# A change to a kernel

A Trainium2 kernel in raw Bass. Each change is traced through the code before it is run; then its result is given, and at the end why.

## The inputs

The reference program's inputs, by name, type and shape:

~~~text
x: float32 [1250, 512]
src: int32 [20000]
dst: int32 [20000]
edge_attr_4: float32 [20000, 4]
edge_attr_8: float32 [20000, 8]
L0_gnn_Wq: float32 [512, 512]
L0_gnn_Wk: float32 [512, 512]
L0_gnn_Wv: float32 [512, 512]
L0_gnn_Wo: float32 [512, 512]
L0_gnn_ln1_g: float32 [512]
L0_gnn_ln1_b: float32 [512]
L0_gnn_ln2_g: float32 [512]
L0_gnn_ln2_b: float32 [512]
L0_gnn_W1: float32 [512, 256]
L0_gnn_b1: float32 [256]
L0_gnn_W2: float32 [256, 512]
L0_gnn_b2: float32 [512]
L0_ffn_gate_w: float32 [8, 512]
L0_ffn_gate_b: float32 [8]
L0_ffn_w1: float32 [8, 512, 2048]
L0_ffn_b1: float32 [8, 2048]
L0_ffn_w2: float32 [8, 2048, 512]
L0_ffn_b2: float32 [8, 512]
L1_gnn_W_up0: float32 [128, 128]
L1_gnn_W_up1: float32 [128, 128]
L1_gnn_W_mlp1: float32 [8, 64]
L1_gnn_W_mlp2: float32 [64, 64]
L1_gnn_W_mlp3: float32 [64, 64]
L1_gnn_W_mlp4: float32 [64, 512]
L1_gnn_W_out0: float32 [256, 128]
L1_gnn_W_out1: float32 [256, 128]
L1_ffn_Wr_sp: float32 [512, 8]
L1_ffn_br_sp: float32 [8]
L1_ffn_Wr_fq: float32 [512, 8]
L1_ffn_br_fq: float32 [8]
L1_ffn_Ws1: float32 [512, 256]
L1_ffn_bs1: float32 [256]
L1_ffn_Ws2: float32 [256, 512]
L1_ffn_bs2: float32 [512]
L1_ffn_W1_sp: float32 [8, 512, 256]
L1_ffn_b1_sp: float32 [8, 256]
L1_ffn_W2_sp: float32 [8, 256, 512]
L1_ffn_b2_sp: float32 [8, 512]
L1_ffn_W1_fq: float32 [8, 512, 256]
L1_ffn_b1_fq: float32 [8, 256]
L1_ffn_W2_fq: float32 [8, 256, 512]
L1_ffn_b2_fq: float32 [8, 512]
~~~

## The kernel

This version passes the check below. Parts that the changes do not touch are left out, as marked.

~~~python
import math
from contextlib import ExitStack
import concourse.bass as bass
from concourse import mybir
F32 = mybir.dt.float32
F16 = mybir.dt.float16
F32R = mybir.dt.float32r
I32 = mybir.dt.int32
U32 = mybir.dt.uint32
ALU = mybir.AluOpType
ACT = mybir.ActivationFunctionType
X_AXIS = mybir.AxisListType.X
NODES, DIM, EDGES = 1250, 512, 20000
P = 125
TILES = NODES // P
KC = DIM // 128
HEADS, DK = 8, 64
LANES, EPP = 128, 2
HALFB, BLOCKS, REGIONS, REGION, CRING = 64, 2 * TILES, 4, 1024, 8
EMAIN = EDGES // LANES
ETAIL = EDGES - EMAIN * LANES
ECOLS = EMAIN + 1
FILLS = 4
BATCH = 16
GROUP = LANES * EPP
GROUPS = (EDGES + BLOCKS * (GROUP - 1)) // GROUP
GROUPS += GROUPS % 2
ETILES = GROUPS * EPP
SLOTS = ETILES * LANES
QUADS = -(-GROUPS // 4)
EHID = 64
ECHUNKS = -(-ETILES // 8)
REC = 16
EPS = 1e-5
CHUNKS = [(0, 512), (512, 512), (1024, NODES - 1024)]
EXPERTS = 8
CAP0 = int(1.2 * NODES / EXPERTS)
ROWS0 = CAP0 + 1
SPLIT = 32
HALF0 = ROWS0 // 2
HALF0_PARTS = ((0, HALF0 // 16 * 16), (HALF0 // 16 * 16, HALF0))
TILE_PARTS = ((0, P // 8 * 8), (P // 8 * 8, P))
HID0 = 2048
MC0 = HID0 // 128
FF1 = 256
TT1 = (NODES + EXPERTS * (LANES - 1)) // LANES
TT1 += TT1 % 2
ROWS1 = TT1 * LANES
BANKS = ("sp", "fq")
SILU_2MOM = 1.679177
MUL = 128
class Chain:
    def __init__(self, engine, done):
        self.engine, self.done, self.n = engine, done, 0
    def __call__(self, instruction):
        instruction.then_inc(self.done, 1)
        self.n += 1
        self.engine.wait_ge(self.done, self.n)
def gnn_moe_gnn_moe(nc, I, out):
    top = ExitStack()
    used = {}
    def fresh(name):
        used[name] = used.get(name, 0) + 1
        return name if used[name] == 1 else f"{name}_{used[name]}"
# ... lines 65 to 83 left out
    rec_dram = dram("rec_dram", (SLOTS, REC))
    h3_dram = dram("h3_dram", (128, 512 * ECHUNKS))
# ... lines 86 to 91 left out
    with top:
# ... lines 93 to 97 left out
        before = sb("before", [128, 128])
        earlier = sb("earlier", [128, 128])
# ... lines 100 to 105 left out
        def front(KT, V):
            with ExitStack() as st:
# ... lines 108 to 116 left out
                done, moved, upper_moved, v_moved = sems_in(st)(
# ... lines 118 to 121 left out
                pos, recs = sb("pos", [LANES, ECOLS], I32), sb("recs", [LANES, ECOLS, REC])
# ... lines 123 to 127 left out
                rows, base, grp = sb("rows", [LANES, BLOCKS]), sb("base", [LANES, BLOCKS]), sb("grp", [LANES, BLOCKS])
# ... lines 129 to 131 left out
                fill = sb("fill", [LANES, ETILES // FILLS, REC])
# ... lines 133 to 136 left out
                W = [sb(f"Wqkv{i}", [128, KC, DIM]) for i in range(3)]
                ps = pb("ps", [128, 8, 512])
                TOTALS = (6, 7)
                jobs = [(which, j, c0, cn) for which in range(2) for j in range(KC) for c0, cn in CHUNKS]
                jobs += [(2, t, 0, DIM) for t in range(TILES)]
# ... lines 142 to 146 left out
                with nc.Block() as block:
                    @block.sync
                    def _(sp):
# ... lines 150 to 156 left out
                        part = ETILES // FILLS
# ... lines 158 to 165 left out
                        for i, name in enumerate(("L0_gnn_Wq", "L0_gnn_Wk", "L0_gnn_Wv")):
                            sp.dma_start(W[i][:], I[name].rearrange("(k p) n -> p k n", p=128)).then_inc(w_in[i], 16)
# ... lines 168 to 174 left out
                    def _(pool):
# ... lines 176 to 196 left out
                        for c in range(ECOLS):
                            for part, (c0, c1) in enumerate(EDGE_PARTS):
# ... lines 199 to 201 left out
                            batch = c // BATCH
                            if c % BATCH == 0 and batch >= 2:
                                pool.wait_ge(scattered[batch % 2], 16 * BATCH * (batch // 2))
                            pool.indirect_dma_start(
                                out=rec_dram, out_offset=bass.IndirectOffsetOnAxis(ap=pos[0:rows_of, c:c + 1], axis=0),
                                in_=recs[0:rows_of, c, :], in_offset=None).then_inc(scattered[batch % 2], 16)
                        for b in range(2):
                            mine = sum(1 for c in range(ECOLS) if c // BATCH % 2 == b)
                            pool.wait_ge(scattered[b], 16 * mine)
                    @block.vector
                    def _(dve):
# ... lines 213 to 229 left out
                        nc.vector.tensor_copy(rows[:], cum[:, :, ECOLS - 1]).then_inc(rows_ready, 1)
# ... lines 231 to 241 left out
                        for c0, c1 in EDGE_PARTS:
                            mine, wide = slice(c0, c1), [LANES, BLOCKS, c1 - c0]
# ... lines 244 to 249 left out
                            step(nc.vector.scalar_tensor_tensor(out=pos[:, mine], in0=slotI[:, mine], scalar=float(ETILES),
# ... lines 251 to 284 left out
                        step(nc.vector.tensor_scalar(endI[:], grp[:], float(EPP), float(CRING), ALU.mult, ALU.add))
                        for m in range(KC * len(CHUNKS)):
                            n = KC * len(CHUNKS) + m
                            _, j, c0, cn = jobs[n]
                            dve.wait_ge(upper_moved, 2 * (m + 1))
                            for half in range(2):
                                mine, others = slice(DK * half, DK * (half + 1)), slice(DK * (1 - half), DK * (2 - half))
# ... lines 292 to 295 left out
                    def _(pe):
                        pe.wait_ge(consts, 2)
                        pe.wait_ge(rows_ready, 1)
                        nc.tensor.matmul(ps[:, TOTALS[0], 0:BLOCKS], before[:], rows[:], start=True, stop=True)
                        nc.tensor.matmul(ps[:, TOTALS[1], 0:BLOCKS], ones[:], rows[:], start=True, stop=True).then_inc(totals, 1)
# ... lines 301 to 309 left out
                        for n, (which, j, c0, cn) in enumerate(jobs):
# ... lines 311 to 316 left out
                            for k in range(KC):
                                if which < 2:
                                    last = nc.tensor.matmul(ps[:, n % 8, 0:cn], W[which][:, k, 128 * j:128 * (j + 1)],
                                                            HT[:, k, c0:c0 + cn], start=k == 0, stop=k == KC - 1)
                                else:
                                    last = nc.tensor.matmul(ps[:P, n % 8, :], HT[:, k, P * j:P * (j + 1)],
                                                            W[2][:, k, :], start=k == 0, stop=k == KC - 1)
                            last.then_inc(done, 1)
                    @block.scalar
                    def _(act):
# ... lines 327 to 336 left out
                        for n, (which, j, c0, cn) in enumerate(jobs):
                            act.wait_ge(done, n + 1)
# ... lines 339 to 343 left out
                            elif which == 1:
                                for half in range(2):
                                    mine = slice(DK * half, DK * (half + 1))
# ... lines 347 to 350 left out
        def layer_norm(src, dst, gain=None, shift=None, add_to=None, turned_to=None, chunks=None, pool_work=None):
            with ExitStack() as st:
# ... lines 353 to 358 left out
                if gain is not None:
                    gainB, shiftB = sb("gainB", [P, DIM]), sb("shiftB", [P, DIM])
                pe_part, act_part = turning(st, dst, turned_to, chunks, applied) if turned_to is not None else (None, None)
                with nc.Block() as block:
                    if pool_work is not None:
                        block.gpsimd(pool_work)
                    if pe_part is not None:
                        block.tensor(pe_part)
                    if gain is not None:
# ... lines 368 to 372 left out
                    def _(dve):
# ... lines 374 to 382 left out
                        if gain is None:
# ... lines 384 to 393 left out
                        if add_to is not None:
# ... lines 395 to 398 left out
                    def _(act):
                        act.wait_ge(stats_done, 1)
                        nc.scalar.activation(root[:], mv[:, :, 1], ACT.Sqrt, bias=tiny[:P, :]).then_inc(root_done, 1)
                        if act_part is not None:
                            act_part(act)
        def turning(stack, src, dst, chunks, ready=None):
# ... lines 405 to 408 left out
            def pe_part(pe):
                for t in range(TILES):
                    if ready is not None:
# ... lines 412 to 424 left out
        def query_tiles(stack):
            sb = tile_in(stack)
            QF = sb("QF", [128, HEADS, P])
            QS = [sb(f"QS{par}", [128, 2, HEADS, 128], F32R) for par in range(2)]
            q_loaded, upper_ready, tiles_scored, tick = sems_in(stack)("q_loaded", "q_upper_ready", "tiles_scored", "query_tick")
            q_split = sems_in(stack)("q_split0", "q_split1")
            def stage(sp, i):
# ... lines 432 to 447 left out
            return QS, tiles_scored, q_split, stage, split
        def count_edges(LA, stage, split):
            HALFN = NODES // 2
            PARTS = [(0, 512), (512, HALFN - 512)]
            AHEAD = CRING // EPP
            with ExitStack() as st:
                sb, pb = tile_in(st), bank_in(st)
                RECS = sb("recs_in", [128, ETILES, REC])
# ... lines 456 to 460 left out
                srcI, parityI = sb("srcI", [128, ETILES], I32), sb("parityI", [128, ETILES], I32)
                halfS, local, key16 = sb("halfS", [128, ETILES]), sb("local", [128, ETILES]), sb("key16", [128, GROUPS, EPP], F16)
# ... lines 463 to 465 left out
                def groups(engine, body):
# ... lines 467 to 471 left out
                with nc.Block() as block:
                    @block.sync
                    def _(sp):
                        sp.dma_start(RECS[:], rec_dram.rearrange("(p c) w -> p c w", p=128)).then_inc(loaded, 16)
                        stage(sp, 0)
# ... lines 477 to 481 left out
                    def _(pool):
# ... lines 483 to 489 left out
                        groups(pool, grant)
                        split(pool, 0, 0)
                    @block.vector
                    def _(dve):
# ... lines 494 to 496 left out
                        nc.vector.tensor_tensor(local[:].rearrange("p (g t) -> p g t", t=EPP),
                                                RECS[:, :, 1].rearrange("p (g t) -> p g t", t=EPP),
                                                low[:].unsqueeze(2).to_broadcast([128, GROUPS, EPP]), ALU.subtract)
# ... lines 500 to 506 left out
                        def one_hots(g, k):
                            n = EPP * g
                            dve.wait_ge(granted, g + 1)
                            dve.sem_inc(tick, 1)
                            dve.wait_ge(counted, n + EPP)
                            nc.vector.tensor_tensor(ohD[:, EPP * k:EPP * (k + 1), :],
                                                    nodes16[:, 0:2 * HALFB].unsqueeze(1).to_broadcast([128, EPP, 2 * HALFB]),
                                                    key16[:, bass.ds(g, 1), :].rearrange("p a t -> p (a t)")
                                                    .unsqueeze(2).to_broadcast([128, EPP, 2 * HALFB]), ALU.is_equal)
                            for t in range(EPP):
                                last = nc.vector.tensor_scalar(ohS[:, EPP * k + t, :], nodes16[:], halfS[:, bass.ds(n + t, 1)],
                                                               None, ALU.is_equal)
                            last.then_inc(hot, 1)
                        groups(dve, one_hots)
                    @block.tensor
                    def _(pe):
                        pe.wait_ge(cleared, 1)
                        pe.sem_inc(counted, CRING)
                        def sums(g, k, regions):
# ... lines 526 to 528 left out
                            for t in range(EPP):
                                slot = EPP * k + t
# ... lines 531 to 533 left out
                            last.then_inc(counted, EPP)
# ... lines 535 to 545 left out
                    def _(act):
                        act.wait_ge(numbered, 1)
                        act.sem_inc(evicted, REGIONS)
                        for b in range(BLOCKS):
                            i, half = b // 2, b % 2
                            rows = HALFB if half == 0 else P - HALFB
                            first = REGION * (b % REGIONS)
                            if b < BLOCKS - 1:
                                end = act.value_load(endI[0:1, b:b + 1], min_val=CRING, max_val=ETILES + CRING)
                                act.wait_ge(counted, end)
                            else:
                                act.wait_ge(counted, ETILES + CRING)
                            for odd in range(2):
                                nc.scalar.activation(LA[HALFB * half:HALFB * half + rows, i, odd:NODES:2],
                                                     ps[HALFB * odd:HALFB * odd + rows, first:first + HALFN], ACT.Ln,
                                                     bias=least[HALFB * odd:HALFB * odd + rows, :], scale=4.0).then_inc(logged, 1)
# ... lines 562 to 565 left out
        def attend(KT, V, LA, T, QS, tiles_scored, q_split, stage, split):
            with ExitStack() as st:
# ... lines 568 to 587 left out
                with nc.Block() as block:
                    @block.sync
                    def _(sp):
                        stage(sp, 1)
                        with sp.Fori(1, TILES // 2) as r:
                            for par in range(2):
                                stage(sp, 2 * r + par)
# ... lines 595 to 761 left out
        def dense(N, probs, best, bestI, sync_work, pool_work):
            wide = [P, TILES, EXPERTS]
            with ExitStack() as st:
# ... lines 765 to 789 left out
                with nc.Block() as block:
                    @block.sync
                    def _(sp):
# ... lines 793 to 804 left out
                        for i, (t0, t1) in enumerate(x_parts):
# ... lines 806 to 808 left out
                    def _(pool):
                        pool_work(pool)
                        pool.wait_ge(b2_in, 16)
                        for t in range(TILES):
# ... lines 813 to 819 left out
                            for i, (t0, t1) in enumerate(x_parts):
# ... lines 821 to 898 left out
                    def _(act):
                        def sqrt(which, t, have, done):
                            act.wait_ge(have, t + 1)
                            nc.scalar.activation(root[:, which, t % 2:t % 2 + 1], mv[:, which, t % 2, 1:2], ACT.Sqrt,
                                                 bias=tiny[:P, :]).then_inc(done, 1)
# ... lines 904 to 949 left out
                    def _(dve):
                        step = Chain(dve, steps)
                        def moments(which, t, src, done):
                            step(nc.vector.bn_stats(st6[:, which, :], src))
                            nc.vector.bn_aggr(mv[:, which, t % 2, :], st6[:, which, :]).then_inc(done, 1)
                        def inverse(which, t, done):
                            dve.wait_ge(done, t + 1)
# ... lines 957 to 1009 left out
                        dve.wait_ge(gated, TILES)
                        step(nc.vector.tensor_tensor(lg[:], gate_ps[:P, 0:TILES * EXPERTS].rearrange("p (t e) -> p t e", t=TILES),
                                                     biasB[:].unsqueeze(1).to_broadcast(wide), ALU.add))
                        step(nc.vector.tensor_reduce(mx[:], lg[:], X_AXIS, ALU.max))
                        nc.vector.tensor_tensor(lg[:], lg[:], mx[:].unsqueeze(2).to_broadcast(wide),
                                                ALU.subtract).then_inc(logits_in, 1)
                        dve.wait_ge(exped, 1)
                        step(nc.vector.tensor_reduce(zs[:], probs[:], X_AXIS, ALU.add))
                        step(nc.vector.reciprocal(zs[:], zs[:]))
                        step(nc.vector.tensor_tensor(probs[:], probs[:], zs[:].unsqueeze(2).to_broadcast(wide), ALU.mult))
                        for t in range(TILES):
                            best_of = nc.vector.max(best[:, t, :], probs[:, t, :])
                        step(best_of)
                        for t in range(TILES):
                            index_of = nc.vector.max_index(bestI[:, t, :], best[:, t, :], probs[:, t, :])
                        step(index_of)
        def edge_inputs(stack):
            sb = tile_in(stack)
            RECS = sb("RECS_mlp", [128, ETILES, REC])
            W1b, W2b, W3b = sb("W1b", [128, 4, 128]), sb("W2b", [128, 128]), sb("W3b", [128, 128])
            blank, loaded = sems_in(stack)("mlp_blank", "mlp_loaded")
            def clear(pool):
                nc.gpsimd.memset(W1b[:], 0.0)
                nc.gpsimd.memset(W2b[:], 0.0)
                nc.gpsimd.memset(W3b[:], 0.0).then_inc(blank, 1)
            def load(sp):
                sp.dma_start(RECS[:], rec_dram.rearrange("(p c) w -> p c w", p=128)).then_inc(loaded, 16)
                sp.wait_ge(blank, 1)
                for tile in range(8):
                    half = tile % 2
                    sp.dma_start(W1b[REC * tile + 8:REC * (tile + 1), tile // 2, EHID * half:EHID * (half + 1)], I["L1_gnn_W_mlp1"]).then_inc(loaded, 16)
                for half in range(2):
                    mine = slice(EHID * half, EHID * (half + 1))
                    sp.dma_start(W2b[mine, mine], I["L1_gnn_W_mlp2"]).then_inc(loaded, 16)
                    sp.dma_start(W3b[mine, mine], I["L1_gnn_W_mlp3"]).then_inc(loaded, 16)
            return (RECS, (W1b, W2b, W3b), loaded, 16 * 13), load, clear
        def edge_layers(stack, inputs, banks):
            RECS, W, loaded, all_loaded = inputs
            sb = tile_in(stack)
            done = sems_in(stack)("layer_done0", "layer_done1")
            out = sems_in(stack)("layer_out0", "layer_out1")
            stored = sems_in(stack)(*[f"hidden_stored{b}" for b in range(4)])
            fT, h1, h2 = sb("fTe", [128, 2, 128]), sb("h1e", [128, 2, 512]), sb("h2e", [128, 2, 512])
            h3 = sb("h3e", [128, 4, 512])
            scales = (1 / math.sqrt(8), SILU_2MOM / math.sqrt(EHID), SILU_2MOM / math.sqrt(EHID))
            def where(step):
                r, rest = divmod(step, 8)
                stage, x = divmod(rest, 2)
                batch = 2 * r + x
                cols = 64 * min(8, ETILES - 8 * batch)
                return r, stage, x, batch, cols
            def on_pe(pe, step):
                r, stage, x, batch, cols = where(step)
                if batch >= ECHUNKS:
                    return
                if step == 0:
                    pe.wait_ge(loaded, all_loaded)
                if 4 * r + stage > 0:
                    pe.wait_ge(out[x], 4 * r + stage)
                if stage == 0:
                    tiles = cols // 64
                    last = nc.tensor.transpose(banks[x][0:REC * tiles, 0:128],
                                               RECS[:, 8 * batch:8 * batch + tiles, :].rearrange("p t w -> p (t w)"), ident[:])
                elif stage == 1:
                    for j in range(cols // 128):
                        used = REC * cols // 64
                        last = nc.tensor.matmul(banks[x][:, 128 * j:128 * (j + 1)], W[0][0:used, j, :], fT[0:used, x, :],
                                                start=True, stop=True)
                else:
                    src = (h1, h2)[stage - 2]
                    last = nc.tensor.matmul(banks[x][:, 0:cols], W[stage - 1][:], src[:, x, 0:cols], start=True, stop=True)
                last.then_inc(done[x], 1)
            def on_act(act, step):
                r, stage, x, batch, cols = where(step)
                if batch >= ECHUNKS:
                    return
                act.wait_ge(done[x], 4 * r + stage + 1)
                if stage == 0:
                    used = REC * cols // 64
                    nc.scalar.activation(fT[0:used, x, :], banks[x][0:used, 0:128], ACT.Copy).then_inc(out[x], 1)
                else:
                    if stage == 3 and batch >= 4:
                        act.wait_ge(stored[batch % 4], 16 * (batch // 4))
                    dst = (h1[:, x, 0:cols], h2[:, x, 0:cols], h3[:, batch % 4, 0:cols])[stage - 1]
                    nc.scalar.activation(dst, banks[x][:, 0:cols], ACT.Silu, scale=scales[stage - 1]).then_inc(out[x], 1)
            def store(sp, batch):
                cols = 64 * min(8, ETILES - 8 * batch)
                sp.wait_ge(out[batch % 2], 4 * (batch // 2) + 4)
                sp.dma_start(h3_dram[:, 512 * batch:512 * batch + cols], h3[:, batch % 4, 0:cols]).then_inc(stored[batch % 4], 16)
            def all_stored(sp):
                for b in range(4):
                    sp.wait_ge(stored[b], 16 * len(range(b, ECHUNKS, 4)))
            return on_pe, on_act, store, all_stored
        def place_choices(N, best, bestI, weight, slot_in, slot_out, sync_work, edges):
            with ExitStack() as st:
                sb, pb = tile_in(st), bank_in(st)
                steps, numbered, w8_ready, turned, first_out, second_out, compared, ranked = sems_in(st)(
                    "place_steps", "nodes_numbered", "w8_ready", "turned", "first_out", "second_out", "compared", "ranked")
                upper_in, lower_in, unit_in, rows_in, owned, own_ready, bases_ready, slot_steps, sent = sems_in(st)(
                    "upper_in", "lower_in", "unit_in", "rows_in", "owned", "own_ready", "bases_ready", "slot_steps", "rows_sent")
                idxF = sb("idxF", [P, TILES, 2])
                oh = sb("oh", [P, 2, TILES, EXPERTS])
                w8, tmp, routed = (sb("w8", [P, TILES, EXPERTS]), sb("tmp", [P, TILES, EXPERTS]),
                                   sb("routed", [P, TILES, EXPERTS]))
                w8T = sb("w8T", [SPLIT + EXPERTS, NODES], F32R)
                ohT = sb("ohT", [SPLIT + EXPERTS, 2, NODES], F32R)
                unit = sb("unit", [SPLIT + EXPERTS, EXPERTS], F32R)
                (zeroed,) = sems_in(st)("zeroed")
                junk, same = sb("junk", [P, 2, NODES]), sb("same", [P, 2, P])
                own = sb("own", [P, TILES, 2])
                parts = sb("parts", [P, TILES, 2, 3])
                rank, keep = sb("rank", [P, TILES, 2]), sb("keep", [P, TILES, 2])
                base, node, nodeF = (sb("base", [P, TILES, 2]), sb("node", [P, TILES, 2], I32),
                                     sb("nodeF", [P, TILES, 2]))
                place, kept = sb("place", [P, TILES, 2]), sb("kept", [P, TILES, 2])
                ps = pb("ps", [128, 2, 2048])
                wide = [P, TILES, EXPERTS]
                OWN = 1280
                layer_pe, layer_act, store_hidden, all_stored = edge_layers(st, edges, [ps[:, x, 1536:2048] for x in range(2)])
                LAYERS = 8 * -(-ECHUNKS // 2)
                FIRST, SECOND = 8, 24
                with nc.Block() as block:
                    @block.sync
                    def _(sp):
                        sync_work(sp)
                        for b in range(ECHUNKS):
# ... lines 1136 to 1163 left out
                    def _(dve):
# ... lines 1165 to 1179 left out
                        for first in (0, SPLIT):
                            rows = slice(first, first + EXPERTS)
                            nc.vector.tensor_copy(unit[rows, :], ident[rows, rows]).then_inc(unit_in, 1)
# ... lines 1183 to 1192 left out
                        for c, copied in enumerate((first_out, second_out)):
# ... lines 1194 to 1259 left out
                    def _(act):
# ... lines 1261 to 1265 left out
                        def by_tile(rows):
                            return rows.rearrange("e (t n) -> e t n", n=P)
# ... lines 1268 to 1301 left out
        def experts0(first):
            with ExitStack() as st:
# ... lines 1304 to 1323 left out
                with nc.Block() as block:
                    def load_rows(sp, e, b):
                        rows = xin0[bass.ds(e * ROWS0, ROWS0), :].rearrange("(c p) d -> p c d", p=HALF0)
                        for p0, p1 in HALF0_PARTS:
                            sp.dma_start(xe[b][p0:p1], rows[p0:p1]).then_inc(x_loaded[b], 16)
# ... lines 1329 to 1357 left out
                    def _(pool):
                        def store(r, b):
                            pool.wait_ge(back_moved, 2 * (2 * r + b + 1) + 2)
                            pool.sem_inc(tick, 1)
                            rows = yout0[bass.ds((2 * r + b) * ROWS0, ROWS0), :].rearrange("(c p) d -> p c d", p=HALF0)
                            pool.dma_start(rows, ye[b][:]).then_inc(stored[b], 16)
# ... lines 1364 to 1467 left out
        def send_rows(stack, picks):
# ... lines 1469 to 1474 left out
            W = sb("Wup", [128, 2, MUL])
# ... lines 1476 to 1481 left out
            jobs = [(t, *pick) for t in range(TILES) for pick in picks]
            per_tile = len(picks)
            def load(sp):
                sp.dma_start(W[:, 0, :], I["L1_gnn_W_up0"]).then_inc(wup_in, 16)
                sp.dma_start(W[:, 1, :], I["L1_gnn_W_up1"]).then_inc(wup_in, 16)
# ... lines 1487 to 1493 left out
            def fetch(pool):
                for n, (t, source, slots, _) in enumerate(jobs):
# ... lines 1496 to 1502 left out
            def on_pe(pe):
# ... lines 1504 to 1511 left out
                def mix(t):
# ... lines 1513 to 1515 left out
                    for q in range(4):
                        last = nc.tensor.matmul(up_ps[:P, MUL * q:MUL * (q + 1)], NT[:, t % 2, q, :], W[:, min(q, 1), :],
# ... lines 1518 to 1550 left out
            def on_dve(dve, between):
                step = Chain(dve, steps)
                for n, (t, _, _, weight) in enumerate(jobs):
# ... lines 1554 to 1568 left out
        def messages(MSG, picks):
            BATCH = 8
            FULL, REST = ETILES // BATCH, ETILES % BATCH
            OHY = 4
            with ExitStack() as st:
                sb, pb = tile_in(st), bank_in(st)
                RECS = sb("RECS", [128, ETILES, REC])
                (recs_loaded,) = sems_in(st)("recs_loaded")
                arrived = sems_in(st)(*[f"rows_arrived{t}" for t in range(BATCH)])
# ... lines 1578 to 1584 left out
                srcI = sb("srcI", [128, ETILES], I32)
                local_dst = sb("local_dst", [128, GROUPS + BATCH // EPP, EPP])
                idx = sb("idx", [128, 2, BATCH], I32)
                rows = sb("rows", [128, BATCH, DIM])
                lane = sb("lane", [128, HALFB])
                oh, ohy = sb("oh", [128, 2, BATCH, HALFB]), sb("ohy", [128, OHY, 4, HALFB])
# ... lines 1591 to 1593 left out
                def rounds(engine, body):
                    with engine.Fori(0, FULL // 2) as r:
                        for par in range(2):
                            body(2 * r + par, par, BATCH)
                    for g in range(FULL // 2 * 2, FULL):
                        body(g, g % 2, BATCH)
                    if REST:
                        body(FULL, FULL % 2, REST)
                with nc.Block() as block:
                    @block.sync
                    def _(sp):
# ... lines 1605 to 1609 left out
                        for c in range(ECHUNKS):
                            if c == 2:
                                store_rows(sp)
                            if c >= 2:
                                sp.wait_ge(weighed, BATCH // 2 * (c - 1))
                            cols = 64 * min(BATCH, ETILES - BATCH * c)
                            sp.dma_start(h3[:, c % 2, 0:cols], h3_dram[:, 512 * c:512 * c + cols]).then_inc(h3_in[c % 2], 16)
                    @block.gpsimd
                    def _(pool):
                        nc.gpsimd.iota(lane[:], pattern=[[1, HALFB]], base=0, channel_multiplier=0,
                                       allow_small_or_imprecise_dtypes=True).then_inc(numbered, 1)
                        pool.sem_inc(products, BATCH)
# ... lines 1622 to 1624 left out
                        def gather(g, par, tiles):
                            nc.gpsimd.tensor_copy(idx[:, par, 0:tiles], srcI[:, bass.ds(BATCH * g, tiles)]).then_inc(idx_ready, 1)
                            pool.wait_ge(idx_ready, g + 2)
                            pool.sem_inc(tick, 1)
                            for t in range(tiles):
                                pool.wait_ge(products, BATCH * g + t + 1)
                                pool.sem_inc(tick, 1)
                                pool.indirect_dma_start(
                                    out=rows[:, t, :], out_offset=None, in_=up_dram,
# ... lines 1634 to 1637 left out
                    def _(pe):
                        def weigh(g, par, pair):
                            if pair == 0:
                                pe.wait_ge(h3_in[par], 16 * (g // 2 + 1) if isinstance(g, int) else 8 * g + 16 - 8 * par)
                            pe.wait_ge(products, BATCH * g + 2 * pair + BATCH - 2)
                            for half in range(2):
                                mine = slice(EHID * half, EHID * (half + 1))
# ... lines 1645 to 1647 left out
                        def sum_tile(t):
                            first, last_of = t % EPP == 0, t % EPP == EPP - 1
                            bank, ohs, pr = t // EPP % 2, ohy[:, t % OHY], prod[:, t % 2]
# ... lines 1651 to 1666 left out
                        def work(g, par, tiles):
                            for t in range(tiles):
                                n = BATCH * g + t
                                if t % 2 == 0:
# ... lines 1671 to 1673 left out
                                    elif tiles == BATCH:
                                        weigh(g + 1, 1 - par, 0)
                                pe.wait_ge(products, n + 1 + BATCH)
                                pe.wait_ge(weighted, n + 1 + BATCH)
                                if t % EPP == 0:
                                    pe.wait_ge(taken, BATCH // EPP * g + t // EPP + 1)
# ... lines 1680 to 1682 left out
                    def _(act):
                        def work(g, par, tiles):
                            act.wait_ge(one_hots, g + 1)
                            act.sem_inc(tick, 1)
                            for t in range(tiles):
                                act.wait_ge(summed, BATCH * g + t + 1 + BATCH - OHY)
                                act.sem_inc(tick, 1)
                                for i in range(4):
                                    last = nc.scalar.activation(ohy[:, t % OHY, i, :], oh[:, par, t, :], ACT.Copy,
                                                                scale=RECS[:, bass.ds(BATCH * g + t, 1), 4 + i])
# ... lines 1693 to 1697 left out
                    def _(dve):
                        def take_sums(g1, bank):
                            block = dve.value_load(blockI[0:1, bass.ds(g1, 1)], min_val=0, max_val=BLOCKS - 1)
                            dve.wait_ge(summed, EPP * g1 + BATCH)
                            dve.wait_ge(taken, g1 + 1)
                            sums = MSG[:, bass.ds(block, 1), :].rearrange("p a n -> p (a n)")
                            nc.vector.tensor_tensor(sums, sums, acc[:, bank, :], ALU.add).then_inc(taken, 1)
                        def mark(batch, par, tiles):
                            wide = [128, tiles, HALFB]
                            dst = local_dst[:, bass.ds(BATCH // EPP * batch, tiles // EPP), :].rearrange("p g t -> p (g t)")
                            nc.vector.tensor_tensor(oh[:, par, 0:tiles], lane[:].unsqueeze(1).to_broadcast(wide),
                                                    dst.unsqueeze(2).to_broadcast(wide), ALU.is_equal).then_inc(one_hots, 1)
                        CLEAR, FIRST = 4, 12
                        nc.vector.memset(MSG[:, 0:FIRST, :], 0.0)
                        nc.vector.memset(acc[:], 0.0)
                        def between(t):
                            if t < (BLOCKS - FIRST) // CLEAR:
                                nc.vector.memset(MSG[:, FIRST + CLEAR * t:FIRST + CLEAR * (t + 1), :], 0.0).then_inc(cleared, 1)
                            elif t == BLOCKS // CLEAR - 1:
                                dve.wait_ge(recs_loaded, 16)
                                nc.vector.tensor_copy(srcI[:], RECS[:, :, 0]).then_inc(idx_ready, 1)
                                nc.vector.memset(local_dst[:, GROUPS:, :], -1.0)
                                nc.vector.tensor_tensor(local_dst[:, 0:GROUPS], RECS[:, :, 1].rearrange("p (g t) -> p g t", t=EPP),
                                                        low[:].unsqueeze(2).to_broadcast([128, GROUPS, EPP]), ALU.subtract
                                                        ).then_inc(local, 1)
                            elif t == BLOCKS // CLEAR:
                                dve.wait_ge(w_loaded, 32)
                                nc.vector.tensor_scalar(W4[:], W4[:], SILU_2MOM / math.sqrt(EHID), None, ALU.mult).then_inc(w_scaled, 1)
                                dve.wait_ge(w_scaled, 1)
                                nc.vector.tensor_scalar(W4[:, 384:512], W4[:, 384:512], 1 / math.sqrt(3), None, ALU.mult
                                                        ).then_inc(w_scaled, 1)
                            elif t == BLOCKS // CLEAR + 1:
                                dve.wait_ge(numbered, 1)
                                dve.wait_ge(local, 1)
                                mark(0, 0, BATCH)
                        mix_on_dve(dve, between)
                        dve.wait_ge(cleared, (BLOCKS - FIRST) // CLEAR)
                        dve.sem_inc(summed, BATCH)
                        dve.sem_inc(weighted, BATCH)
                        dve.sem_inc(taken, 1)
                        def work(g, par, tiles):
                            for t in range(tiles):
                                n = BATCH * g + t
                                dve.wait_ge(summed, n + BATCH - 1)
                                dve.wait_ge(weighed, BATCH // 2 * g + t // 2 + 1)
                                dve.wait_ge(arrived[t], 16 * (g + 1))
                                pr = prod[:, t % 2, :, :]
                                w = w_ps[:, t % 4, :].rearrange("p (b c) -> p b c", c=MUL)
                                s = rows[:, t, :].rearrange("p (b c) -> p b c", c=MUL)
                                nc.vector.tensor_tensor(pr[:, 0:2, :], w[:, 0:2, :], s[:, 0:1, :].to_broadcast([128, 2, MUL]), ALU.mult)
                                nc.vector.tensor_tensor(pr[:, 2:8, :].rearrange("p (a m) c -> p a m c", a=2),
                                                        w[:, 2:4, :].unsqueeze(2).to_broadcast([128, 2, 3, MUL]),
                                                        s[:, 1:4, :].unsqueeze(1).to_broadcast([128, 2, 3, MUL]), ALU.mult
                                                        ).then_inc(products, 1)
                                if t == 0 and tiles == BATCH:
                                    dve.wait_ge(weighted, BATCH * g + BATCH)
                                    if isinstance(g, int) and g + 1 == FULL:
                                        mark(g + 1, 1 - par, REST)
                                    else:
                                        mark(g + 1, 1 - par, BATCH)
                                if t % 2 == 1:
                                    take_sums(BATCH // EPP * g + t // 2, (t // 2 + 1) % 2)
                        rounds(dve, work)
                        take_sums(GROUPS, (GROUPS - 1) % 2)
        def tail(MSG, N, top_of, slots, expertI, load_bank, load_biases):
            BOTH = 2 * EXPERTS
            parts = ((0, 4), (4, 8), (8, TILES))
            wide = [P, 2 * TILES, EXPERTS]
            with ExitStack() as st:
                sb, pb = tile_in(st), bank_in(st)
                wout_in, wg_in, ws1_in, ws2_in, bs2_in = sems_in(st)("wout_in", "wg_in", "ws1_in", "ws2_in", "bs2_in")
                bias_turned, bias_ready = sems_in(st)("bias_turned", "bias_ready")
                turned_m, moved_m, mixed, added, stats_done, root_done, steps, scaled = sems_in(st)(
                    "sums_turned", "sums_moved", "mixed", "added", "ln_stats", "ln_root", "ln_steps", "ln_scaled")
                normed, turned_n, moved_n, gated, gated_out, logits_done, shifted_x = sems_in(st)(
                    "normed", "rows_turned", "rows_moved", "gated", "gates_out", "logits_done", "x_shifted")
                reversed_ready, logits_in, exped, chosen, totals, slots_ready, experts_ready = sems_in(st)(
                    "reversed_ready", "logits_in", "exped", "chosen", "totals_ready", "slots_ready", "experts_ready")
                hid_done, hid_moved, y_done, y_added, ones_set = sems_in(st)("hid_done", "hid_moved", "y_done", "y_added", "ones_set")
                (sent,) = sems_in(st)("rows_sent0")
                W = sb("Wout", [128, 4, MUL])
                mT = sb("mT", [128, 2, 2, 4, P])
                st6, mv = sb("st6", [P, TILES, 6]), sb("mv", [P, TILES, 2])
                root, rstd, shift = sb("root", [P, TILES]), sb("rstd", [P, TILES]), sb("shift", [P, TILES])
                Wg, gbias, gT = sb("Wg", [128, KC, BOTH]), sb("gbias", [BOTH, 1]), sb("gT", [BOTH, 4 * P])
                Ws1, Ws2, bs2 = sb("Ws1", [128, KC, FF1]), sb("Ws2", [128, 2, DIM]), sb("bs2B", [P, DIM])
                braw, bT = sb("braw", [2, 128]), sb("bT", [128, 2])
                hT = sb("hT", [128, 2, NODES])
                lg, probs, oh, before_me = sb("lg", wide), sb("probs", wide), sb("oh", wide), sb("before_me", wide)
                mx, zs, first_of = sb("mx", [P, 2 * TILES]), sb("zs", [P, 2 * TILES]), sb("first_of", [P, 2 * TILES])
                rev, again, again8 = sb("rev", [P, EXPERTS]), sb("again", [P, BOTH, TILES]), sb("again8", [P, 2, EXPERTS])
                cum = sb("cum", [P, BOTH, TILES])
                grp, gI, start = sb("grp", [P, BOTH]), sb("gI", [P, BOTH], I32), sb("start", [P, BOTH])
                slotF, at_least = sb("slotF", [P, 2 * TILES]), sb("at_least", [P, 2, TT1, EXPERTS - 1])
                ef = sb("ef", [P, 2 * TT1])
                sums_ps, mix_ps = pb("sums_ps", [128, 2, 512]), pb("mix_ps", [128, 2, 512])
                turn_ps, gate_ps, hid_ps = pb("turn_ps", [128, 512]), pb("gate_ps", [128, 512]), pb("hid_ps", [128, 2, 512])
                TOTALS = BOTH * TILES
                pairs = [(((1, 0), (0, 3)), 0)] + [(((0, i), (1, 1 + i)), 2) for i in range(3)]
                jobs = [(m, c0, cn) for c0, cn in CHUNKS for m in range(2)]
                PLACE = 2
                with nc.Block() as block:
                    @block.sync
                    def _(sp):
                        sp.dma_start(W[:, 0:2, :], I["L1_gnn_W_out0"].rearrange("(k p) n -> p k n", p=128)).then_inc(wout_in, 16)
                        sp.dma_start(W[:, 2:4, :], I["L1_gnn_W_out1"].rearrange("(k p) n -> p k n", p=128)).then_inc(wout_in, 16)
                        sp.dma_start(braw[:], I["L1_ffn_bs1"].rearrange("(m p) -> m p", p=128)).then_inc(wg_in, 16)
                        for b, bank in enumerate(BANKS):
                            own = slice(EXPERTS * b, EXPERTS * (b + 1))
                            sp.dma_start(Wg[:, :, own], I["L1_ffn_Wr_" + bank].rearrange("(k p) n -> p k n", p=128)).then_inc(wg_in, 16)
                            sp.dma_start(gbias[own, :], I["L1_ffn_br_" + bank].rearrange("(e n) -> e n", n=1)).then_inc(wg_in, 16)
                        sp.dma_start(bs2[:], row(I["L1_ffn_bs2"]).broadcast_to([P, DIM])).then_inc(bs2_in, 16)
                        sp.dma_start(Ws1[:], I["L1_ffn_Ws1"].rearrange("(k p) n -> p k n", p=128)).then_inc(ws1_in, 16)
# ... lines 1811 to 1834 left out
                    def _(pe):
# ... lines 1836 to 1843 left out
                        def mix(t):
# ... lines 1845 to 1849 left out
                            for q, (chunks, w) in enumerate(pairs):
                                for n, (side, c) in enumerate(chunks):
                                    last = nc.tensor.matmul(mix_ps[:P, t % 2, MUL * q:MUL * (q + 1)], mT[:, t % 2, side, c, :],
                                                            W[:, w + n, :], start=n == 0, stop=n == 1)
# ... lines 1854 to 1880 left out
                        def lift(n):
                            m, c0, cn = jobs[n]
# ... lines 1883 to 1891 left out
                        def lower(t):
                            if t == 0:
                                pe.wait_ge(ws2_in, 16)
                                pe.wait_ge(added, 2 * TILES)
                                pe.wait_ge(hid_moved, len(jobs))
# ... lines 1897 to 1902 left out
                        for s in range(TILES + 5):
# ... lines 1904 to 1912 left out
                            for i, (t0, t1) in enumerate(parts):
# ... lines 1914 to 1923 left out
                        for n in range(PLACE, len(jobs)):
# ... lines 1925 to 1928 left out
                    def _(act):
                        def move_sums(t):
                            if t >= 2:
                                act.wait_ge(mixed, t - 1)
                            for half in range(2):
                                act.wait_ge(turned_m, 2 * t + half + 1)
                                rows = HALFB if half == 0 else P - HALFB
                                nc.scalar.activation(
                                    mT[:, t % 2, :, :, HALFB * half:HALFB * half + rows],
                                    sums_ps[:, half, :].rearrange("p (c s n) -> p s c n", c=4, s=2)[:, :, :, 0:rows],
# ... lines 1939 to 1957 left out
                        for s in range(TILES + 4):
# ... lines 1959 to 1967 left out
                            for i, (t0, t1) in enumerate(parts):
# ... lines 1969 to 1973 left out
                        for n, (m, c0, cn) in enumerate(jobs):
# ... lines 1975 to 2053 left out
        def bank_weights(stack, bank, up=None):
            sb = tile_in(stack)
            up = sb("bankW1_" + bank, [128, EXPERTS, KC, FF1]) if up is None else up
            down = sb("bankW2_" + bank, [128, EXPERTS, FF1 // 128, DIM])
            (loaded,) = sems_in(stack)("bank_loaded_" + bank)
            def load(sp, experts=(0, EXPERTS)):
                mine = slice(*experts)
# ... lines 2061 to 2085 left out
        def experts1(expertI, first, space, N_rows, slots_of_second, biases, picks, result):
# ... lines 2087 to 2090 left out
            with ExitStack() as st:
# ... lines 2092 to 2096 left out
                order = [*range(covered, EXPERTS), *range(covered)]
# ... lines 2098 to 2115 left out
                with nc.Block() as block:
# ... lines 2117 to 2119 left out
                    def _(sp):
                        def rows_of(n):
# ... lines 2122 to 2125 left out
                            rows = slice((n % TT1) * LANES, (n % TT1 + 1) * LANES)
                            sp.dma_start(xe[n % RING][:], xin1[BANKS[n // TT1]][rows, :]).then_inc(rows_in[n % RING], 16)
                        for n in range(N + 3):
# ... lines 2129 to 2137 left out
                            if n % 2 == 1 and 0 <= turn < EXPERTS:
                                e = order[turn]
# ... lines 2140 to 2147 left out
                    def fetch(pool, bank, t, dst, done):
                        source, slots, _ = picks[bank]
                        pool.indirect_dma_start(out=dst, out_offset=None, in_=source,
                                                in_offset=bass.IndirectOffsetOnAxis(ap=slots(t), axis=0)).then_inc(done, 16)
                    @block.gpsimd
                    def _(pool):
# ... lines 2154 to 2157 left out
                        for n in range(N):
                            rows = slice((n % TT1) * LANES, (n % TT1 + 1) * LANES)
# ... lines 2160 to 2163 left out
                            pool.dma_start(yout1[BANKS[n // TT1]][rows, :], ye[n % STORES]).then_inc(stored[n % STORES], 16)
# ... lines 2165 to 2176 left out
                    def _(pe):
# ... lines 2178 to 2185 left out
                        def up(n):
                            W, _, loaded = resident[n // TT1]
# ... lines 2188 to 2193 left out
                            for k in range(KC):
                                last = nc.tensor.matmul(hid_ps[:, n % 2, 0:FF1], xT[:, n % 2, k, :],
                                                        W[:, bass.ds(e, 1), k, :].rearrange("p a n -> p (a n)"),
# ... lines 2197 to 2206 left out
                        def down(n):
                            W = resident[n // TT1][1]
# ... lines 2209 to 2212 left out
                            for m in range(FC):
                                last = nc.tensor.matmul(y_ps[:, n % 2, :], hidT[:, n % 2, m, :],
                                                        W[:, bass.ds(e, 1), m, :].rearrange("p a n -> p (a n)"),
# ... lines 2216 to 2249 left out
                    def _(dve):
                        def add(bank, t, rows):
                            nc.vector.scalar_tensor_tensor(out=X[:, t, :], in0=rows, scalar=picks[bank][2](t),
# ... lines 2253 to 2278 left out
        with ExitStack() as attention:
# ... lines 2280 to 2283 left out
            QS, tiles_scored, q_split, stage, split = query_tiles(attention)
            count_edges(LA, stage, split)
            attend(KT, V, LA, FT, QS, tiles_scored, q_split, stage, split)
        with ExitStack() as moe:
# ... lines 2288 to 2303 left out
            with ExitStack() as ffn:
# ... lines 2305 to 2311 left out
                picks = [(yout1[bank], lambda t, b=b: slots[:, 2 * t + b:2 * t + b + 1], lambda t, b=b: top_of[:, 2 * t + b:2 * t + b + 1])
                         for b, bank in enumerate(BANKS)]
# ... lines 2314 to 2321 left out
def kernel(**inputs):
    import numpy as _np
    import concourse.bacc as _bacc
    from concourse import mybir as _mybir
    from concourse.bass_utils import run_bass_kernel_spmd as _run
# ... lines 2327 to 2335 left out
~~~

## The check

Each version is built for the chip and then run in the instruction-level simulator with its race detector on. The run must end, and the outputs must be finite and agree with the reference within bounds. A version can fail by a data race, a semaphore race, a deadlock, NaN or inf, wrong values, a read of memory that it has not written, or a refusal by the build. The simulator fills memory that was never written with NaN and refuses most reads of bytes that still belong to an earlier tile. The race detector takes semaphore waits and drains, with what follows from them, as order. Queue order serves between TensorE's matmuls and transposes, except in the row-tile case below; on another engine it does not order a compute instruction's write after an earlier compute instruction's read, whatever the distance. It also counts as data races, when nothing orders them, two engines on one PSUM bank and 32-partition quadrant, reads included; two matmuls from different row tiles of one tiling mode into one bank and quadrant; and two Pool instructions in which different Q7 cores both read or both write the same 16 partitions, the cores being counted from each operand's start partition. A wait on an engine's compute instruction covers its earlier compute instructions. Most reads of SBUF or PSUM bytes last written under another tensor's name are refused, padding included.

## Change 1, to the kernel above

~~~diff
--- before.py
+++ after.py
@@ -1,3 +1,4 @@
+import itertools
 import math
 from contextlib import ExitStack
 import concourse.bass as bass
@@ -1058,23 +1059,41 @@
                 batch = 2 * r + x
                 cols = 64 * min(8, ETILES - 8 * batch)
                 return r, stage, x, batch, cols
+            def first_layer(pe, r, batches):
+                jobs = []
+                for x, batch in enumerate(batches):
+                    pe.wait_ge(out[x], 4 * r + 1)
+                    groups = min(8, ETILES - 8 * batch) // 2
+                    order = (0, 1, 2, 3) if x == 0 else (2, 3, 0, 1)
+                    jobs.append([(x, j) for j in order if j < groups])
+                for both in itertools.zip_longest(*jobs):
+                    for job in both:
+                        if job is None:
+                            continue
+                        x, j = job
+                        rows = slice(64 * (j // 2), 64 * (j // 2 + 1))
+                        last = nc.tensor.matmul(banks[x][:, 128 * j:128 * (j + 1)], W[0][rows, j, :], fT[rows, x, :],
+                                                start=True, stop=True)
+                        if job == jobs[x][-1]:
+                            last.then_inc(done[x], 1)
             def on_pe(pe, step):
                 r, stage, x, batch, cols = where(step)
                 if batch >= ECHUNKS:
                     return
                 if step == 0:
                     pe.wait_ge(loaded, all_loaded)
+                if stage == 1:
+                    paired = batch - x + 1 < ECHUNKS
+                    if paired and x == 0:
+                        return
+                    first_layer(pe, r, [batch - 1, batch] if paired else [batch])
+                    return
                 if 4 * r + stage > 0:
                     pe.wait_ge(out[x], 4 * r + stage)
                 if stage == 0:
                     tiles = cols // 64
                     last = nc.tensor.transpose(banks[x][0:REC * tiles, 0:128],
                                                RECS[:, 8 * batch:8 * batch + tiles, :].rearrange("p t w -> p (t w)"), ident[:])
-                elif stage == 1:
-                    for j in range(cols // 128):
-                        used = REC * cols // 64
-                        last = nc.tensor.matmul(banks[x][:, 128 * j:128 * (j + 1)], W[0][0:used, j, :], fT[0:used, x, :],
-                                                start=True, stop=True)
                 else:
                     src = (h1, h2)[stage - 2]
                     last = nc.tensor.matmul(banks[x][:, 0:cols], W[stage - 1][:], src[:, x, 0:cols], start=True, stop=True)
~~~

### Trace

1. The diff, in order.
   - Hunk 1 imports `itertools`.
   - Hunk 2a adds `first_layer`. It waits on `out[x]`, matmuls from `W[0]` and `fT` on 64 rows into `banks[x]`, and increments `done[x]`.
   - Hunk 2b makes `on_pe` return early for stage 1. Step x=0 of a pair issues nothing, and step x=1 issues both.
   - Hunk 2c removes the 128-row stage 1 loop.
   - No tile, bank or semaphore is added.

2. Sizes. TILES=10, BLOCKS=20, GROUP=256. GROUPS=(20000+20*255)//256=25100//256=98, which is already even. ETILES=196 and ECHUNKS=25. Batches 0 to 23 have 8 tiles (cols 512). Batch 24 has 4 tiles (cols 256), with r=12 and x=0; batch 25 does not exist. LAYERS=104.

3. Is the arithmetic of the halved contraction right? `load` fills `W1b[REC * tile + 8:REC * (tile + 1), tile // 2, ...]`. For j=0 the nonzero rows come from tiles 0 and 1, rows 8-15 and 24-31. For j=1 they lie in 32-63, for j=2 in 64-95, for j=3 in 96-127. `rows = slice(64 * (j // 2), 64 * (j // 2 + 1))` gives 0-63 for j=0,1 and 64-127 for j=2,3. Every nonzero row is inside, and the dropped ones hold zeros from `memset(W1b[:], 0.0)`. The sums keep their values.

4. Last trip, batch 24. At step 98 (r=12, stage 1, x=0), `paired = 24 - 0 + 1 < 25` is false, so `first_layer(pe, 12, [24])` runs with groups=4//2=2 and jobs (0,0),(0,1), rows 0-63. ACT wrote `fT[0:64, 0, :]` with used=16*256//64=64. No unwritten row is read. Step 99 has batch 25 and returns before stage 1 is tested. This trip is sound.

5. Semaphores for a full pair, r=0. PE steps 0 and 1 transpose into both banks and raise `done[0]` and `done[1]` to 1. ACT copies to `fT` and raises `out[0]`, `out[1]` to 1. PE step 2 returns; step 3 waits `out[0]>=1`, `out[1]>=1`, as 4r+1 requires. Each `done[x]` gets one increment, at (0,3) and at (1,1), reaching 2, which ACT stage 1 awaits as 4*0+1+1. For r=5 the wait is 21 and `done` reaches 22. Each bank's earlier ACT read is thus finished before it is overwritten. The counts agree with the removed code.

6. Can the late issue of x=0 deadlock? PE step 3 needs ACT steps 0 and 1 only; ACT step 2 needs PE step 3. In plain step order no cycle arises. A cycle would need other work between steps 2 and 3 of a round in which ACT waits ahead of PE's step 3. The interleaving lines of `place_choices` are left out; the printed `FIRST, SECOND = 8, 24` are whole rounds. Nothing printed shows a cycle.

7. Are the operands legal? fp32 stationary and moving operands both start at partition 0 or both at 64, with K=64. The output is 128 partitions by 128 columns, inside one bank. Row tiles starting at 0 or 64 match the Trainium skill's TensorE page on tile positions, which takes the row from where the operands start in SBUF. Legal.

8. Which banks are written? `ps` is [128, 2, 2048] fp32, so each x spans 8 KiB, four banks. `ps[:, x, 1536:2048]` starts at byte 6144 of that span, so it is bank 3 for x=0 and bank 7 for x=1. All four j of one x write that same bank at columns 128j, on all four quadrants.

9. Do different row tiles now meet in one bank? The x=0 order is 0,1,2,3; the x=1 order is 2,3,0,1. The interleaved issue is:
   - (0,0): rows 0-63, bank 3
   - (1,2): rows 64-127, bank 7
   - (0,1): rows 0-63, bank 3
   - (1,3): rows 64-127, bank 7
   - (0,2): rows 64-127, bank 3
   - (1,0): rows 0-63, bank 7
   - (0,3): rows 64-127, bank 3
   - (1,1): rows 0-63, bank 7

   Adjacent matmuls always use different banks. Bank 3, however, gets (0,0),(0,1) from row tile 0 and then (0,2),(0,3) from row tile 64. Bank 7 gets the reverse.

10. Does anything order (0,1) before (0,2)? The only waits in `first_layer` are the two `out[x]` waits, both before the first matmul. Between (0,1) and (0,2) stands only (1,3). That one shares its row tile with (0,2), so queue order serves (1,3) to (0,2). It is on the other row tile than (0,1), so the two can run at once, and no wait or drain stands between them. The chain is broken there. Likewise (1,3) to (1,0) would pass through (0,2), again across row tiles.

11. Might the disjoint columns or the in-order completion rescue it? The Trainium skill's PSUM page says that different row tiles may not access one bank at the same time, that software must synchronize them, and that two TensorE writes from different row tiles of one tiling mode into one bank and quadrant raise the collision error. Columns 128-255 against 256-383 still share bank and quadrants. Completion in program order does not keep two streams from overlapping, since the TensorE page lets matmuls on different row groups run about 4 ns apart. The interleave likely puts (0,2) behind (1,3) in time, but that is timing, not a semaphore, and the check does not take queue order between different row tiles of one tiling mode in one bank and quadrant.

12. Neighbours. Stage 0 transposes and stages 2 and 3 use 128 rows in full mode, which is not the same tiling mode, and `out` waits separate them. Batch 24 alone stays on row tile 0. So the pairs of step 10 remain, in each of the 12 paired rounds.

13. Weighing. Values, counts and coverage of `fT` and `W1b` hold, and no deadlock follows from printed lines. The unordered row-tile pair (0,1)/(0,2) in bank 3 exists on every schedule from r=0. The expected result is a data race reported as a PSUM bank conflict. The remaining doubt is whether the intervening matmul on the second row tile is credited as order.

Verdict before the run: it fails with a data race (chance of passing: 14 in 100).

### Result

The version failed with a data race.

~~~text
PsumBankConflict: PSUM bank conflict (core 0): PE WRITE(ps_3) and the earlier PE WRITE(ps_3) both use PSUM bank 3, partitions 0-31, and nothing orders them: the earlier instruction is PE instruction #2960 and engine PE is only synchronized with PE instructions through #2957. PSUM collision: two Tensor Engine matmuls from different row tiles (stationary operands at SBUF partitions 0 and 64, tiling mode 64x128) write the same PSUM bank quadrant (partitions 0-127 and 0-127) without ordering. The PE array runs different row tiles of one tiling mode concurrently; on trn2 this is NRT error 1004 (PSUM_COLLISION) at 4 or more fp32 columns per matmul and silently wrong sums at 1-2 columns.
Prior Instruction I-6311 :  PE Matmult out=[dt.float32@ps_3_set+1664:[[4096, 128], [1, 128]]] in=[dt.float32@fTe_set:[[256, 64], [1, 128]], dt.float32@W1b_set+128:[[512, 64], [1, 128]]] start_tensor_calc=True stop_tensor_calc=True tile_size=(64, 128) tile_position=(0, 0) 
Current Instruction I-6313 :  PE Matmult out=[dt.float32@ps_3_set+1792:[[4096, 128], [1, 128]]] in=[dt.float32@fTe_set+16384:[[256, 64], [1, 128]], dt.float32@W1b_set+33024:[[512, 64], [1, 128]]] start_tensor_calc=True stop_tensor_calc=True tile_size=(64, 128) tile_position=(64, 0) 
~~~

## Trying a fix

Steps 9 to 11 found this. PE #2960 is (0,2), at SBUF partition 64 and `ps_3_set+1792`, and the earlier write at `+1664` is (0,1), at partition 0, both in bank 3. The repair needs a semaphore wait where both banks change row tile.

~~~diff
--- before.py
+++ after.py
@@ -1049,4 +1049,5 @@
             sb = tile_in(stack)
             done = sems_in(stack)("layer_done0", "layer_done1")
+            (tile_turn,) = sems_in(stack)("layer_tile_turn")
             out = sems_in(stack)("layer_out0", "layer_out1")
             stored = sems_in(stack)(*[f"hidden_stored{b}" for b in range(4)])
@@ -1067,5 +1068,8 @@
                     order = (0, 1, 2, 3) if x == 0 else (2, 3, 0, 1)
                     jobs.append([(x, j) for j in order if j < groups])
-                for both in itertools.zip_longest(*jobs):
+                for turn, both in enumerate(itertools.zip_longest(*jobs)):
+                    if turn == 2:
+                        last.then_inc(tile_turn, 1)
+                        pe.wait_ge(tile_turn, r + 1)
                     for job in both:
                         if job is None:
~~~

In each pair the increment rides on (1,3), whose completion covers (0,1) and (1,2), so both banks are quiet before the row tiles swap. Rounds 0 to 11 reach counts 1 to 12; batch 24 has two turns and neither increments nor waits. PE waits only for an instruction already issued, so no cycle arises. One more semaphore is needed, which likely fits. A fault elsewhere, hidden by the first, is the main doubt. Chance of passing: 88 in 100.

The patched version passed the check.

The run confirms that the one added wait ends the race and that the extra semaphore fits; the patched version was not run on a chip. The patch cures the fault and keeps both halved contractions. The price is order: (0,2) and (1,0) now wait until (1,3) has completed. The cause's "PE #2960 is (0,2)" is false: the message gives #2960 to the earlier write, (0,1).

## Why change 1 failed

The rule is in the check's text, the message and the Trainium skill's PSUM page: different row tiles of one tiling mode must not write one PSUM bank and quadrant at once, and software must order them. Before the change, stage 1 contracted over `0:used`, 128 rows or 64 in batch 24, always from partition 0. With one row tile, queue order served.

The chip hazard is real as a class. Whether this pair overlaps there is not run and unclear: (1,3) shares (0,2)'s row tile, and the TensorE page has matmuls start and end in program order.

The trace in hindsight. Step 10 decided it, and steps 8 and 9 hold on banks and row tiles. Recounted: 98 groups, 196 tiles, 25 batches, 12 paired rounds. Step 6 rested on the left-out interleaving of `place_choices`; the failing run stopped at the race, but the patched version keeps the late issue of x=0 and ran to the end, so its answer of no deadlock is borne out. The doubt left in step 13, whether the matmul in between counts as order, is settled for the checker: it does not. For the chip it stays open.

To carry over. When a matmul's contraction is cut into slices starting at different partitions, list for each PSUM bank and 32-partition quadrant the row tiles of one tiling mode that write it, and look for a semaphore wait or a drain that orders the one before the other. Interleaving another bank's matmuls is not such a wait for the checker.
